# A change to a kernel

A Trainium2 kernel in Tile. Each change is traced through the code before it is run; then its result is given, and at the end why.

## The inputs

From the reference program:

~~~python
kernel_name = 'mk_conv_preact_d2_conv_nchw256_c8e142'
def setup_inputs(seed: int = 0):
    np.random.seed(seed)
    _w = jnp.asarray
    def _rec_inputs():
        import jax
        import jax.numpy as jnp
        _gk = jax.random.key(seed)
        x = -0.0003482 + 1 * jax.random.normal(jax.random.fold_in(_gk, 1), (8, 256, 96, 96), jnp.float32)
        return x
    x = _rec_inputs()
    def _L0_conv_setup():
        import jax, jax.numpy as jnp
        import numpy as np
        NUM_HEADS = 8
        EPS = 1e-12
        def pconv(x, w, b=None):
            y = jnp.einsum('bchw,oc->bohw', x, w)
            if b is not None:
                y = y + b[None, :, None, None]
            return y
        def l2_normalize_lastdim(z):
            n = jnp.sqrt(jnp.sum(jnp.real(z * jnp.conj(z)), axis=-1, keepdims=True))
            return z / jnp.maximum(n, EPS)
        key = jax.random.key(seed)
        ks = jax.random.split(key, 9)
        b, c, h, w = (8, 256, 96, 96)
        scale = 0.02
        x = jax.random.normal(ks[0], (b, c, h, w), dtype=jnp.float32)
        w1 = jax.random.normal(ks[1], (c, c), dtype=jnp.float32) * scale
        b1 = jax.random.normal(ks[2], (c,), dtype=jnp.float32) * scale
        w2 = jax.random.normal(ks[3], (c, c), dtype=jnp.float32) * scale
        b2 = jax.random.normal(ks[4], (c,), dtype=jnp.float32) * scale
        w3 = jax.random.normal(ks[5], (c, c), dtype=jnp.float32) * scale
        b3 = jax.random.normal(ks[6], (c,), dtype=jnp.float32) * scale
        w_out = jax.random.normal(ks[7], (c, c), dtype=jnp.float32) * scale
        temperature = jnp.ones((NUM_HEADS, 1, 1), dtype=jnp.float32)
        return {'x': x, 'w1': w1, 'b1': b1, 'w2': w2, 'b2': b2, 'w3': w3, 'b3': b3, 'w_out': w_out, 'temperature': temperature}
    _L0_conv_all = _L0_conv_setup()
    _L0_conv_in = {k: v for k, v in _L0_conv_all.items() if k in ('w1', 'b1', 'w2', 'b2', 'w3', 'b3', 'w_out', 'temperature', )}
    del _L0_conv_all
    def _L1_conv_setup():
        import jax, jax.numpy as jnp
        import numpy as np
        EPS = 1e-06
        key = jax.random.key(seed)
        ks = jax.random.split(key, 7)
        B, C, H, W = (8, 256, 128, 128)
        ratio = 8
        d = C // ratio
        x = jax.random.normal(ks[0], (B, C, H, W), dtype=jnp.float32)
        Wq = jax.random.normal(ks[1], (d, C), dtype=jnp.float32) * 0.05
        bq = jax.random.normal(ks[2], (d,), dtype=jnp.float32) * 0.05
        Wk = jax.random.normal(ks[3], (d, C), dtype=jnp.float32) * 0.05
        bk = jax.random.normal(ks[4], (d,), dtype=jnp.float32) * 0.05
        Wv = jax.random.normal(ks[5], (C, C), dtype=jnp.float32) * 0.05
        bv = jax.random.normal(ks[6], (C,), dtype=jnp.float32) * 0.05
        return {'x': x, 'Wq': Wq, 'bq': bq, 'Wk': Wk, 'bk': bk, 'Wv': Wv, 'bv': bv}
    _L1_conv_all = _L1_conv_setup()
    _L1_conv_in = {k: v for k, v in _L1_conv_all.items() if k in ('Wq', 'bq', 'Wk', 'bk', 'Wv', 'bv', )}
    del _L1_conv_all
    return {
        "x": x,
        "L0_conv_w1": _L0_conv_in["w1"],
        "L0_conv_b1": _L0_conv_in["b1"],
        "L0_conv_w2": _L0_conv_in["w2"],
        "L0_conv_b2": _L0_conv_in["b2"],
        "L0_conv_w3": _L0_conv_in["w3"],
        "L0_conv_b3": _L0_conv_in["b3"],
        "L0_conv_w_out": _L0_conv_in["w_out"],
        "L0_conv_temperature": _L0_conv_in["temperature"],
        "L1_conv_Wq": _L1_conv_in["Wq"],
        "L1_conv_bq": _L1_conv_in["bq"],
        "L1_conv_Wk": _L1_conv_in["Wk"],
        "L1_conv_bk": _L1_conv_in["bk"],
        "L1_conv_Wv": _L1_conv_in["Wv"],
        "L1_conv_bv": _L1_conv_in["bv"],
    }
~~~

## The kernel

This version passes the check below. Parts that the changes do not touch are left out, as marked.

~~~python
from contextlib import ExitStack
from math import pi, sin
import concourse.bass as bass
import concourse.tile as tile
from concourse import mybir
from concourse.masks import make_identity
from concourse._compat import with_exitstack
F32 = mybir.dt.float32
AF = mybir.ActivationFunctionType
ALU = mybir.AluOpType
AX = mybir.AxisListType
P = 128
KC = 2
HEAD = 32
D = 32
ROWS = 8
TR = 4
NZ = 33
NH = 8
GN_EPS = 1e-5
NORM_EPS = 1e-12
KSUM_EPS = 1e-6
@with_exitstack
def two_layer_kernel(ctx: ExitStack, tc: tile.TileContext, x, w1t, b1, w2t, b2, w3, b3, wot, temp,
                     wqt, bq, wkt, bk, wvt, bv, gavg, gmat, tmat, out):
    nc = tc.nc
    B, C, H, W = x.shape
    HW = H * W
    NT = H // ROWS
    TW = ROWS * W
    CH = 384
    PR = CH // W
    NC = HW // CH
    NB = 4
    NS = NC // NB
    assert C == KC * P and H == W and TW == 2 * CH and NT == 2 * NS and NC == 2 * NT and W <= P and PR == TR
    const = ctx.enter_context(tc.tile_pool(name="const", bufs=1))
    one = ctx.enter_context(tc.tile_pool(name="one", bufs=1))
    two = ctx.enter_context(tc.tile_pool(name="two", bufs=2))
    ring = ctx.enter_context(tc.tile_pool(name="ring", bufs=4))
    psum = ctx.enter_context(tc.tile_pool(name="psum", bufs=5, space=bass.MemoryType.PSUM))
    dram = ctx.enter_context(tc.tile_pool(name="dram", bufs=1, space=bass.MemoryType.DRAM))
    pacc = ctx.enter_context(tc.tile_pool(name="pacc", bufs=3, space=bass.MemoryType.PSUM))
    x_v = x.rearrange("b (k p) h w -> b p k (h w)", p=P)
    out_v = out.rearrange("b (k p) h w -> b p k (h w)", p=P)
    arenas = [const.tile([P, KC, HW], F32, name=f"arena{i}") for i in range(2)]
    def x_of(b):
        return arenas[b % 2]
    def y_of(b):
        return arenas[1 - b % 2]
    def x_col(h):
        if h < H // 2:
            t, r = divmod(h, PR)
        elif h == H // 2:
            t, r = 0, 2 * PR - 1
        else:
            t = (H - h) // PR
            r = 2 * PR - 1 - (H - h) % PR
        return ((NT - 1 - t) * ROWS + r) * W
    def chunk_rows(c):
        t, half = NT - 1 - c // 2, c % 2
        if not half:
            return [(PR * t, PR)]
        return [(H - PR * t - PR + 1, PR)] if t else [(H - PR + 1, PR - 1), (H // 2, 1)]
    def acc_tile(name):
        return pacc.tile([P, 512], F32, tag="acc", name=name)
    def ring_tile(name):
        return ring.tile([P, 6 * C], F32, tag="ring", name=name)
    def ps_tile(name):
        return psum.tile([P, 512], F32, tag="ps", name=name)
    def load_x(b, t):
        for c in (2 * (NT - 1 - t), 2 * (NT - 1 - t) + 1):
            for h, n in chunk_rows(c):
                nc.sync.dma_start(out=x_of(b)[:, :, x_col(h):x_col(h) + n * W], in_=x_v[b, :, :, h * W:(h + n) * W])
# ... lines 75 to 79 left out
    ident = const.tile([P, P], F32, name="ident")
    make_identity(nc, ident)
    ones = const.tile([P, P], F32, name="ones")
    nc.vector.memset(ones, 1.0)
    mask4 = const.tile([P, D + 4], F32, name="mask4")
    nc.vector.memset(mask4, 0.0)
    gsel = const.tile([P, NZ, 4], F32, name="gsel")
    nc.vector.memset(gsel, 0.0)
    esel = const.tile([P, 4], F32, name="esel")
# ... lines 89 to 94 left out
    rep4 = const.tile([P, P], F32, name="rep4")
# ... lines 96 to 98 left out
    sel8 = const.tile([P, 8 * D], F32, name="sel8")
    nc.vector.tensor_copy(sel8.rearrange("p (i d) -> p i d", d=D), rep4[:, 0:8].unsqueeze(2).to_broadcast([P, 8, D]))
    NX = 6
    xT = const.tile([P, NX, 2, C + 2], F32, name="xT")
    nc.vector.memset(xT, 1.0)
    turn = [0, 0]
    def xt_slot(sums=False):
        turn[sums] += 1
        return xT[:, NX - 2 + turn[1] % 2 if sums else turn[0] % (NX - 2)]
    at = const.tile([P, KC, NZ + 3, NH], F32, name="at")
    nc.vector.memset(at, 0.0)
    gavg_sb = const.tile([P, P], F32, name="gavg_sb")
# ... lines 111 to 118 left out
    half = const.tile([P, 1], F32, name="half")
    nc.vector.memset(half, 1.0)
    nc.vector.memset(half[0:W], 0.5 ** 0.5)
    epsb = const.tile([P, 1], F32, name="epsb")
    nc.vector.memset(epsb, GN_EPS)
    wo = const.tile([P, KC, C], F32, name="wo")
    wo_v = wot.rearrange("(n q) o -> q n o", q=HEAD)
    wv = const.tile([P, KC, C], F32, name="wv")
    nc.scalar.dma_start(out=wv, in_=wvt.rearrange("(k p) o -> p k o", p=P))
    wkq0 = const.tile([P, KC, 2, D], F32, name="wkq0")
    for c, v in enumerate((wkt, wqt)):
        nc.scalar.dma_start(out=wkq0[:, :, c, :], in_=v.rearrange("(k p) o -> p k o", p=P))
    b12col = const.tile([P, 4], F32, name="b12col")
    b3col = const.tile([P, KC], F32, name="b3col")
    bkq4 = const.tile([P, 2], F32, name="bkq4")
    tcol = const.tile([P, KC], F32, name="tcol")
# ... lines 135 to 149 left out
    csn = const.tile([P, 3, H], F32, name="csn")
    N = H // 2
# ... lines 152 to 157 left out
    rt = dram.tile([H, 2 * W], F32, name="rt")
# ... lines 159 to 172 left out
    def window(h):
        v = rt[h:h + TR, 1:1 + W]
        return bass.AP(v.tensor, v.offset, [[1, W], [2 * W, TR], [1, W]])
    def stats_chunk(st, b, c):
        for k in range(KC):
            nc.vector.bn_stats(out=st[:, k, c, :], in_=x_of(b)[:, k, c * CH:(c + 1) * CH])
    def new_stats(name):
        return two.tile([P, KC, NC, 6], F32, tag="st", name=name)
    def group_norm(st, name):
        mv = two.tile([P, KC, 2], F32, tag="mv", name=f"mv_{name}")
# ... lines 183 to 189 left out
        dm = two.tile([P, KC], F32, tag="dm", name=f"dm_{name}")
        nc.vector.tensor_sub(dm, mv[:, :, 0], pm[:, 0:KC])
        dv = two.tile([P, KC], F32, tag="dv", name=f"dv_{name}")
        nc.scalar.activation(dv, dm, AF.Square)
        nmean = two.tile([P, KC], F32, tag="nmean", name=f"nmean_{name}")
# ... lines 195 to 197 left out
        sd = two.tile([P, KC], F32, tag="sd", name=f"sd_{name}")
        nc.scalar.activation(sd, pv[:, 0:KC], AF.Sqrt, bias=epsb)
        rstd = two.tile([P, KC], F32, tag="rstd", name=f"rstd_{name}")
        nc.vector.reciprocal(rstd, sd)
        return nmean, rstd, mv, dm
    def image(t):
        return t.rearrange("p k (h w) -> p k h w", w=W)
    def even_odd(b, u):
        nr = PR if u < NT else 1
        t = ring_tile(f"eo_{b}_{u}").rearrange("p (c k n) -> p c k n", c=2, k=KC)
        x_t = image(x_of(b))
        rows = [PR * u + i for i in range(nr)]
        if u in (0, NT):
            parts = [(0, 1)] + ([(1, nr)] if nr > 1 else [])
        else:
            parts = [(0, nr)]
        for lo, hi in parts:
            n = hi - lo
            ra = x_col(rows[lo]) // W
            rp = x_col((H - rows[lo]) % H) // W
            back = slice(rp, rp - n if rp >= n else None, -1)
            for c in range(2):
                eng = nc.vector if u in (0, 1, NT) or b == 0 and u % 2 else nc.gpsimd
                op = (eng.tensor_add, eng.tensor_sub)[c]
                pop = (nc.gpsimd.tensor_add, nc.gpsimd.tensor_sub)[c]
                d = t[:, c, :, 0:nr * W].rearrange("p k (h w) -> p k h w", w=W)
                op(d[:, :, lo:hi, 1:W], x_t[:, :, ra:ra + n, 1:W], x_t[:, :, back, W - 1:0:-1])
                pop(d[:, :, lo:hi, 0:1], x_t[:, :, ra:ra + n, 0:1], x_t[:, :, back, 0:1])
        return t, nr * W
    s0 = {}
    def pair_sums(b):
        st0 = new_stats(f"st0_{b}")
        acc = [acc_tile(f"acc{c}_{b}") for c in range(2)]
        def products(t, np_, first, last):
            for c in range(2):
                for m in range(KC):
                    mm = nc.tensor.matmul(acc[c][:, m * C:m * C + (KC - m) * P], lhsT=t[0:np_, c, m * P:(m + 1) * P],
                                          rhs=t[0:np_, c, m * P:C], start=(first and m == 0), stop=(last and c == 1),
                                          skip_group_check=True)
                    if first and m:
                        tc.keep_in_program_order(mm)
        pending, first = None, True
        us = [*range(NT - 1, -1, -1), NT]
        ahead = even_odd(b, us[0])
        for u in us:
            eo, cols = ahead
            for i in range(0, cols, P):
                if i == 0 and u < NT:
                    ahead = even_odd(b, u - 1 if u else NT)
                np_ = min(P, cols - i)
                pt = ps_tile(f"eoT_{b}_{u}_{i}")
                for c in range(2):
                    for k in range(KC):
                        nc.tensor.transpose(pt[0:np_, c * C + k * P:c * C + (k + 1) * P], eo[:, c, k, i:i + np_], ident)
                t = xt_slot(True)
                weight = half[0:np_] if u in (0, NT) and i == 0 else 1.0
                nc.scalar.activation(t[0:np_, :, 0:C], pt[0:np_, :].rearrange("p (c n) -> p c n", c=2), AF.Copy,
                                     scale=weight)
                if pending is not None:
                    products(*pending, first, False)
                    first = False
                pending = (t, np_)
                if b and u < NT and i:
                    stats_chunk(st0, b, 2 * (NT - 1 - u) + i // P - 1)
                yield
        if not b:
            for c in range(NC):
                stats_chunk(st0, b, c)
        s0[b] = st0, acc, products, pending
    y0 = {}
    m0 = {}
    def attention(b):
        st0, acc, products, pending = s0.pop(b)
# ... lines 271 to 273 left out
        nc.sync.dma_start(out=wl[:, :, 2 * C:3 * C], in_=w3.rearrange("(k p) i -> p k i", p=P))
        w12, w3n = wl[:, :, 0:2 * C], wl[:, :, 2 * C:3 * C]
        nmean, rstd, mv, dm = yield from group_norm(st0, f"a{b}")
        pm = ps_tile(f"mu_{b}")
        for k in range(KC):
            nc.tensor.matmul(pm[0:1, k * P:(k + 1) * P], lhsT=mv[:, k, 0:1], rhs=ident, start=True, stop=True)
        scr = [ring_tile(f"scr{i}_{b}") for i in range(3)]
        mu = scr[0][0:1, 4 * C:6 * C].rearrange("p (c n) -> p c n", c=2)
        nc.vector.tensor_copy(mu[:, 0, :], pm[0:1, 0:C])
        nc.vector.tensor_scalar_mul(mu[:, 1, :], mu[:, 0, :], -2.0 * HW)
        nc.vector.tensor_mul(dm, dm, rstd)
        yield 2
        pb = ps_tile(f"qkm_{b}")
        for k in range(KC):
            nc.tensor.matmul(pb[0:1, :], lhsT=dm[:, k:k + 1], rhs=w12[:, k, :], start=(k == 0), stop=False,
                             skip_group_check=True)
        for k in range(4):
            nc.tensor.matmul(pb[0:1, k * P:(k + 1) * P], lhsT=b12col[:, k:k + 1], rhs=ident, start=False, stop=(k == 3),
                             skip_group_check=True)
        yield 1
        qkm = scr[1][0:1, :].rearrange("p (c n) -> p c n", c=3)
        nc.scalar.copy(qkm[:, 0, :], pb[0:1, :])
        nc.vector.tensor_scalar_mul(qkm[:, 1, :], qkm[:, 0, :], 2.0 * HW)
        nc.vector.tensor_mul(qkm[:, 2, :], qkm[:, 0, :], qkm[:, 1, :])
        for m in range(KC):
            nc.tensor.matmul(acc[0][:, m * C:m * C + (KC - m) * P], lhsT=mu[:, 1, m * P:(m + 1) * P],
                             rhs=mu[:, 0, m * P:C], start=False, stop=False, skip_group_check=True)
        products(*pending, False, True)
        yield 1
        CW = 3 * P
        odd = scr[2][:, 4 * C:4 * C + CW]
        nc.scalar.copy(odd, acc[1][:, 0:CW])
        cov = scr[2][:, 0:4 * C].rearrange("p (c n) -> p c n", c=2)
        nc.vector.tensor_add(cov[:, 0, 0:CW], acc[0][:, 0:CW], odd)
        nc.vector.tensor_sub(cov[:, 1, 0:CW], acc[0][:, 0:CW], odd)
        yield 2
        pt = ps_tile(f"covT_{b}")
        for c in range(2):
            nc.tensor.transpose(pt[:, c * P:(c + 1) * P], cov[:, c, P:2 * P], ident)
# ... lines 313 to 315 left out
        def block(c, k, m):
            i = (0, 1, 3, 2)[2 * k + m] * P
            return cov[:, c, i:i + P]
        yield 2
        prod = scr[0][:, 0:4 * C].rearrange("p (k n) -> p k n", k=KC)
        for m in range(KC):
            pv = ps_tile(f"cw_{b}_{m}")
            for k in range(KC):
                nc.tensor.matmul(pv, lhsT=block(0, k, m), rhs=w12[:, k, :], start=(k == 0), stop=(k == KC - 1))
            nc.vector.scalar_tensor_tensor(prod[:, m, :], in0=pv, scalar=rstd[:, m:m + 1], in1=w12[:, m, :],
                                           op0=ALU.mult, op1=ALU.mult)
            yield 1
        pu = ps_tile(f"cw2_{b}")
        for m in range(KC):
            for k in range(KC):
                nc.tensor.matmul(pu[:, m * C:(m + 1) * C], lhsT=block(1, k, m), rhs=w12[:, k, C:2 * C],
                                 start=(k == 0), stop=(k == KC - 1))
        cw2 = scr[2][:, 4 * C:6 * C].rearrange("p (k n) -> p k n", k=KC)
        for m in range(KC):
            nc.scalar.activation(cw2[:, m, :], pu[:, m * C:(m + 1) * C], AF.Copy, scale=rstd[:, m:m + 1])
        yield 2
        pl = ps_tile(f"lg_{b}")
        lg = [pl[:, m * P:(m + 1) * P] for m in range(KC)]
        for m in range(KC):
            r = slice(m * P, (m + 1) * P)
            for k in range(KC):
                nc.tensor.matmul(lg[m], lhsT=w12[:, k, r], rhs=cw2[:, k, r], start=(k == 0), stop=False)
            nc.tensor.matmul(lg[m], lhsT=qkm[:, 1, r], rhs=qkm[:, 0, C + m * P:C + (m + 1) * P],
                             start=False, stop=True)
            yield 1
        pk = ps_tile(f"ssk_{b}")
        for k in range(KC):
            nc.tensor.matmul(pk[:, 0:C], lhsT=ones, rhs=prod[:, k, C:2 * C], start=(k == 0), stop=False)
        nc.tensor.matmul(pk[:, 0:C], lhsT=ones[0:1, :], rhs=qkm[:, 2, C:2 * C], start=False, stop=True)
        rk = scr[0][:, 4 * C:5 * C]
        nc.scalar.activation(rk, pk[:, 0:C], AF.Sqrt, scale=0.5 * HW)
        nc.vector.tensor_scalar_max(rk, rk, NORM_EPS)
        nc.vector.reciprocal(rk, rk)
        yield 1
        pq = ps_tile(f"ssq_{b}")
        for m in range(KC):
            r = slice(m * P, (m + 1) * P)
            for k in range(KC):
                nc.tensor.matmul(pq[:, m:m + 1], lhsT=prod[:, k, r], rhs=ones[:, 0:1], start=(k == 0), stop=False)
            nc.tensor.matmul(pq[:, m:m + 1], lhsT=qkm[:, 2, r], rhs=ones[0:1, 0:1], start=False, stop=True)
        rq = one.tile([P, KC], F32, tag="rq", name=f"rq_{b}")
        nc.scalar.activation(rq, pq[:, 0:KC], AF.Sqrt, scale=0.5 * HW)
        nc.vector.tensor_scalar_max(rq, rq, NORM_EPS)
        nc.vector.reciprocal(rq, rq)
        nc.vector.scalar_tensor_tensor(rq, in0=rq, scalar=0.5 * HW, in1=tcol, op0=ALU.mult, op1=ALU.mult)
        yield 3
        for m in range(KC):
            l = two.tile([P, HEAD], F32, tag="l", name=f"l_{b}_{m}")
            for j in range(4):
                s = slice(32 * j, 32 * j + 32)
                nc.vector.tensor_mul(l[s, :], lg[m][s, s], rk[s, m * P + 32 * j:m * P + 32 * j + 32])
            nc.vector.tensor_scalar_mul(l, l, rq[:, m:m + 1])
            nmax = two.tile([P, 1], F32, tag="nmax", name=f"nmax_{b}_{m}")
            nc.vector.reduce_max(nmax, l, axis=AX.X, negate=True)
            ssum = two.tile([P, 1], F32, tag="ssum", name=f"ssum_{b}_{m}")
            nc.scalar.activation(l, l, AF.Exp, bias=nmax, accum_out=ssum)
            nc.vector.reciprocal(ssum, ssum)
            sbd = scr[0][:, 5 * C + m * P:5 * C + (m + 1) * P]
            nc.gpsimd.memset(sbd, 0.0)
            for j in range(4):
                s = slice(32 * j, 32 * j + 32)
                nc.vector.tensor_scalar_mul(sbd[s, s], l[s, :], ssum[s, :])
            yield (5, 2)[m]
            pa = ps_tile(f"at_{b}_{m}")
            nc.tensor.matmul(pa[:, 0:4 * NZ], lhsT=sbd, rhs=gsel.rearrange("p n h -> p (n h)"), start=True, stop=True)
            nc.vector.tensor_copy(at[:, m, 0:NZ, 4 * m:4 * m + 4], pa[:, 0:4 * NZ].rearrange("p (n h) -> p n h", h=4))
            nc.vector.tensor_add(at[:, m, 16, 4 * m:4 * m + 4], esel, pa[:, 64:68])
        yield 1
        MZ = (NZ + 3) * NH
        mz = one.tile([P, KC, MZ], F32, tag="wbig", name=f"mz_{b}")
        for k in range(KC):
            pm = ps_tile(f"mz_{b}_{k}")
            for m in range(KC):
                nc.tensor.matmul(pm[:, 0:MZ], lhsT=w3n[:, m, k * P:(k + 1) * P],
                                 rhs=at[:, m].rearrange("p n h -> p (n h)"), start=(m == 0), stop=(m == KC - 1))
            nc.vector.tensor_scalar_mul(mz[:, k, :], pm[:, 0:MZ], rstd[:, k:k + 1])
            yield 1
        m0[b] = mz, nmean
    def columns(t, k, c, j):
        return t[:, k, c * P:(c + 1) * P] if c < 2 else t[:, k, 2 * P:2 * P + 32]
    def blocks(c):
        return [slice(0, P)] if c < 2 else [slice(32 * j, 32 * j + 32) for j in range(4)]
    def rotate(b):
        y = image(y_of(b))
        ys = one.tile([P, KC, H + 1], F32, tag="ys", name=f"ys_{b}")
        def turned(h, xt, tm):
            pu = ps_tile(f"y_{b}_{h}")
            for r in range(2):
                for k in range(KC):
                    o = (r * KC + k) * (W + 1)
                    nc.tensor.matmul(pu[:, o:o + W + 1], lhsT=xt[0:W, r, k * P:(k + 1) * P], rhs=tm[:, h % TR + r, :],
                                     start=True, stop=True)
            src = pu[:, 0:2 * KC * (W + 1)].rearrange("p (r k w) -> p k w r", r=2, k=KC)
            nc.vector.tensor_copy(y[:, :, :, h:h + 2], src[:, :, W - 1::-1, :])
            nc.vector.tensor_copy(ys[:, :, h:h + 2], src[:, :, W, :])
        def load_r(h):
            tm = two.tile([W, TR, W + 1], F32, tag="tm", name=f"tm_{b}_{h}")
            (nc.scalar if b else nc.sync).dma_start(out=tm[:, :, 0:W], in_=window(h))
            nc.gpsimd.tensor_copy(tm[:, :, W:W + 1], csn[0:W, 2, h:h + TR].unsqueeze(2))
            return tm
        pending = None
        last = (0, H // 2, H - TR)
        groups = [*(g for g in range(0, H, TR) if g not in last), *last]
        tm = load_r(groups[0])
        for h in [g + i for g in groups for i in range(0, TR, 2)]:
            pt = ps_tile(f"xr_{b}_{h}")
            for r in range(2):
                o = x_col(h + r)
                for k in range(KC):
                    nc.tensor.transpose(pt[0:W, r * C + k * P:r * C + (k + 1) * P], x_of(b)[:, k, o:o + W], ident)
            xt = xt_slot()
            nc.scalar.copy(xt[0:W, :, 0:C], pt[0:W, :].rearrange("p (r n) -> p r n", r=2))
            if pending is not None:
                turned(*pending)
            if h % TR == 0 and h != groups[-1]:
                ahead = load_r(groups[groups.index(h) + 1])
            pending = (h, xt, tm)
            if h % TR:
                tm = ahead
            yield
        turned(*pending)
        y0[b] = ys
    st1s = {}
    def images(b):
        mz, nmean = m0.pop(b)
        ys = y0.pop(b)
        x, y = x_of(b), y_of(b)
        nc.vector.tensor_copy(ys[:, :, H:H + 1], nmean.unsqueeze(2))
        pg = ps_tile(f"zs_{b}")
        for c in range(3):
            for j, r in enumerate(blocks(c)):
                for k in range(KC):
                    mm = nc.tensor.matmul(pg[r, c * (H + 1):(c + 1) * (H + 1)], lhsT=columns(mz, k, c, j), rhs=ys[:, k, :],
                                          start=(c == 0 and k == 0), stop=False, skip_group_check=True)
                    if c or k:
                        tc.keep_in_program_order(mm)
        atf = at.rearrange("p m n h -> p m (n h)")
        for c in range(3):
            for j, r in enumerate(blocks(c)):
                for k in range(KC):
                    nc.tensor.matmul(pg[r, c * (H + 1) + H:(c + 1) * (H + 1)], lhsT=columns(atf, k, c, j),
                                     rhs=b3col[:, k:k + 1], start=False, stop=(k == KC - 1), skip_group_check=True)
        beta = one.tile([P, 3], F32, tag="beta", name=f"beta_{b}")
        nc.vector.tensor_copy(beta.unsqueeze(2), pg[:, 0:3 * (H + 1)].rearrange("p (c h) -> p c h", c=3)[:, :, H:H + 1])
        sg = one.tile([P, 3, H], F32, tag="sg", name=f"sg_{b}")
        for c in range(3):
            nc.vector.scalar_tensor_tensor(sg[:, c, :], in0=csn[:, 1, :], scalar=beta[:, c:c + 1],
                                           in1=pg[:, c * (H + 1):c * (H + 1) + H], op0=ALU.mult, op1=ALU.add)
        tab = one.tile([P, 5, H], F32, tag="tab", name=f"tab_{b}")
        for i, (c, o, op) in enumerate(((0, 1, ALU.add), (0, 1, ALU.subtract), (1, 0, ALU.subtract), (1, 0, ALU.add))):
            nc.vector.scalar_tensor_tensor(tab[:, i, :], in0=csn[:, 0, :], scalar=beta[:, c:c + 1], in1=sg[:, o, :],
                                           op0=ALU.mult, op1=op)
        nc.vector.tensor_scalar_mul(tab[:, 4, :], csn[:, 0, :], beta[:, 2:3])
        nc.vector.tensor_mul(sg[:, 2, :], sg[:, 2, :], sg[:, 2, :])
        st1 = new_stats(f"st1_{b}")
        def x_chunk(i):
            return 2 * (NT - 1 - i) if i < NT else 2 * (i - NT) + 1
        def apply(out, k, c, j, i):
            o = 0
            for h, n in chunk_rows(x_chunk(i)):
                mm = nc.tensor.matmul(out[:, o:o + n * W], lhsT=columns(mz, k, c, j), rhs=y[:, k, h * W:(h + n) * W],
                                      start=(k == 0 and o == 0), stop=(k == KC - 1), skip_group_check=True)
                if o and k == 0:
                    tc.keep_in_program_order(mm)
                o += n * W
        def project(i, e):
            c = x_chunk(i)
            n = slice(c * CH, (c + 1) * CH)
            for m in range(KC):
                po = acc_tile(f"po_{b}_{i}_{m}")
                for k in range(KC):
                    nc.tensor.matmul(po[:, 0:CH], lhsT=wo[:, k, m * P:(m + 1) * P], rhs=e[:, k, :],
                                     start=(k == 0), stop=(k == KC - 1))
                nc.vector.tensor_add(x[:, m, n], x[:, m, n], po[:, 0:CH])
            stats_chunk(st1, b, c)
        pending = []
        for i in range(NC):
            if i % 4 == 0:
                p16 = ps_tile(f"z16_{b}_{i}")
                for k in range(KC):
                    for j, r in enumerate(blocks(2)):
                        apply(p16[r], k, 2, j, i + j)
                v16 = two.tile([P, CH], F32, tag="v16", name=f"v16_{b}_{i}")
                v3 = v16.rearrange("p (q h) -> p q h", h=H)
                nc.vector.tensor_add(v3, p16[:, 0:CH].rearrange("p (q h) -> p q h", h=H),
                                     tab[:, 4, :].unsqueeze(1).to_broadcast([P, PR, H]))
                nc.scalar.activation(v16, v16, AF.Square)
                nc.gpsimd.tensor_add(v3, v3, sg[:, 2, :].unsqueeze(1).to_broadcast([P, PR, H]))
            if b + 1 < B and i % 2 and 3 <= i <= NT + 1:
                load_x(b + 1, NT - 1 - (i - 3) // 2)
            e = ring_tile(f"e_{b}_{i}").rearrange("p (t n) -> p t n", t=4)
            for c in range(2):
                pz = ps_tile(f"z_{b}_{i}_{c}")
                for k in range(KC):
                    apply(pz, k, c, 0, i)
                nc.vector.tensor_add(
                    e[:, 2 * c:2 * c + 2, :].rearrange("p t (q h) -> p t q h", h=H),
                    pz[:, 0:CH].rearrange("p (q h) -> p q h", h=H).unsqueeze(1).to_broadcast([P, 2, PR, H]),
                    tab[:, 2 * c:2 * c + 2, :].unsqueeze(2).to_broadcast([P, 2, PR, H]))
            nc.scalar.activation(e, e, AF.Square)
            nc.gpsimd.tensor_add(e[:, 0:2, :], e[:, 0:2, :], e[:, 2:4, :])
            nc.scalar.activation(e[:, 0:2, :], e[:, 0:2, :], AF.Sqrt)
            nc.scalar.activation(e[0:NH, 1, :], v16[32 * (i % 4):32 * (i % 4) + NH, :], AF.Sqrt)
            pending.append((i, e))
            if len(pending) > 2:
                project(*pending.pop(0))
        for p in pending:
            yield 1.5
            project(*p)
        st1s[b] = st1
    l1 = {}
    def layer1(b):
# ... lines 533 to 536 left out
        nmean, rstd, _, _ = yield from group_norm(st1, f"b{b}")
        wkq = one.tile([P, KC, 2, D], F32, tag="wkq", name=f"wkq_{b}")
        wvs = one.tile([P, KC, C], F32, tag="wbig", name=f"wvs_{b}")
        for k in range(KC):
            nc.vector.tensor_scalar_mul(wkq[:, k], wkq0[:, k], rstd[:, k:k + 1])
        pb = ps_tile(f"l1b_{b}")
# ... lines 543 to 547 left out
        bkqs = one.tile([P, 2], F32, tag="bkqs", name=f"bkqs_{b}")
# ... lines 549 to 551 left out
        def kq(c, s):
            k, i = ((s // 2, s % 2) if s < 4 else (0, s - 2)) if c == 0 else ((1, s + 2) if s < 4 else (0, s))
            o = HW - NS * CH + i * CH
            return y_of(b)[:, k, o:o + CH]
# ... lines 556 to 580 left out
        def softplus(c, s):
            n = slice(s * CH, (s + 1) * CH)
            z, e = kq(c, s), ex[:, c, n]
            u = two.tile([P, CH], F32, tag="v16", name=f"spu_{b}_{c}_{s}")
            nc.vector.tensor_scalar_add(u, e, 1.0)
            nc.vector.scalar_tensor_tensor(e, in0=u, scalar=1.0, in1=e, op0=ALU.subtract, op1=ALU.subtract)
            nc.scalar.activation(u, u, AF.Ln, bias=zero)
            nc.vector.tensor_sub(z, z, e)
            nc.vector.tensor_add(z, z, u)
        kx = acc_tile(f"kx_{b}")
        def add_kx(i, xt, kT):
            for j in range(NB):
                nc.tensor.matmul(kx[32 * j:32 * j + 32, 0:C + 1], lhsT=kT[:, 32 * j:32 * j + 32],
                                 rhs=xt[j // 2][:, j % 2, 0:C + 1], start=(i == 0), stop=(i == NS * CH // P - 1))
# ... lines 595 to 631 left out
        pt = ps_tile(f"kxT_{b}")
# ... lines 633 to 635 left out
        ksum = one.tile([P, 1], F32, tag="ksum", name=f"ksum_{b}")
        nc.vector.tensor_copy(ksum, pt[:, C:C + 1])
        kse = one.tile([P, 1], F32, tag="kse", name=f"kse_{b}")
# ... lines 639 to 644 left out
        pd = ps_tile(f"den_{b}")
        for t in range(2):
            for g in range(4):
                nc.tensor.matmul(pd[32 * g:32 * g + 32, 0:CH], lhsT=kse4[:, 4 - 4 * t:4 - 4 * t + 32],
                                 rhs=kq(1, 4 * t + g if 4 * t + g < NS else g), start=(t == 0), stop=(t == 1))
        rec = two.tile([P, CH], F32, tag="v16", name=f"rec_{b}")
        nc.vector.reciprocal(rec, pd[:, 0:CH])
        pa = ps_tile(f"am_{b}")
        for k in range(KC):
            nc.tensor.matmul(pa[:, 0:C], lhsT=kxT[:, k, :], rhs=wvs[:, k, :], start=(k == 0), stop=(k == KC - 1))
        am = own[:, 3 * C + 4:4 * C + 4]
        nc.vector.scalar_tensor_tensor(am, in0=bvs, scalar=ksum, in1=pa[:, 0:C], op0=ALU.mult, op1=ALU.add)
        yield 1
        l1[b] = x, kq, rec, am
    def output(b, x, kq, rec, am):
        def normalize(s):
            t, g = divmod(s, 4)
            pd = acc_tile(f"rec_{b}_{s}")
            nc.tensor.matmul(pd[:, 0:CH], lhsT=sel8[32 * g:32 * g + 32, t * P:(t + 1) * P], rhs=rec[32 * g:32 * g + 32],
                             start=True, stop=True)
            nc.vector.tensor_mul(kq(1, s), kq(1, s), pd[:, 0:CH])
        normalize(0)
        for s in range(NS):
            if s + 1 < NS:
                normalize(s + 1)
            for m in range(KC):
                po = []
                for j in range(NB):
                    ps = ps_tile(f"o_{b}_{s}_{m}_{j}")
                    jj = slice(32 * j, 32 * j + 32)
                    nc.tensor.matmul(ps[:, 0:CH], lhsT=am[jj, m * P:(m + 1) * P], rhs=kq(1, s)[jj], start=True, stop=True)
                    po.append(ps)
                for j in range(NB):
                    r = slice((NB * s + j) * CH, (NB * s + j + 1) * CH)
                    if j < NB - 1:
                        nc.vector.tensor_add(x[:, m, r], x[:, m, r], po[j][:, 0:CH])
                    else:
                        t = two.tile([P, CH], F32, tag="v16", name=f"po_{b}_{s}_{m}_{j}")
                        nc.scalar.copy(t, po[j][:, 0:CH])
                        nc.gpsimd.tensor_add(x[:, m, r], x[:, m, r], t)
                yield 1
            if b + 1 < B and s in (1, NS - 1):
                load_x(b + 1, NT // 4 - 2 - s // 2 // 2)
            for j in range(NB):
                for h, n_ in chunk_rows(NB * s + j):
                    nc.sync.dma_start(out=out_v[b, :, :, h * W:(h + n_) * W], in_=x[:, :, x_col(h):x_col(h) + n_ * W])
    def weave(stage, other):
        due = 0
        for n in stage:
            due += n
            while due >= 1:
                next(other, None)
                due -= 1
    def finish(stage):
        for _ in stage:
            pass
    finish(pair_sums(0))
    turns = rotate(0)
    for b in range(B):
        with tc.manual_schedule(engines={mybir.EngineType.PE}):
            weave(attention(b), turns)
        finish(turns)
        sums = pair_sums(b + 1) if b + 1 < B else iter(())
        weave(images(b), sums)
        weave(layer1(b), sums)
        with tc.manual_schedule(engines={mybir.EngineType.PE, mybir.EngineType.DVE, mybir.EngineType.Pool, mybir.EngineType.SP}):
            weave(output(b, *l1.pop(b)), sums)
            if b + 1 < B:
                turns = rotate(b + 1)
                finish(sums)
_OUT = ((8, 256, 96, 96), 'float32')
def kernel(x, L0_conv_w1, L0_conv_b1, L0_conv_w2, L0_conv_b2, L0_conv_w3, L0_conv_b3, L0_conv_w_out,
# ... lines 717 to 722 left out
    def t(a):
        return _np.ascontiguousarray(_np.asarray(a).T)
# ... lines 725 to 745 left out
    for name, a in ins:
        a = _np.ascontiguousarray(a)
        arrays[f"in_{name}_dram"] = a
        args.append(nc.dram_tensor(f"in_{name}_dram", a.shape, _mybir.dt.from_np(a.dtype),
                                   kind="ExternalInput").ap())
    shape, dtype = _OUT
    args.append(nc.dram_tensor("out_0_dram", shape, _mybir.dt.from_np(_np.dtype(dtype)),
# ... lines 753 to 758 left out
~~~

## The check

Each version is built for the chip and then run in the instruction-level simulator with its race detector on. The run must end, and the outputs must be finite and agree with the reference within bounds. A version can fail by a data race, a semaphore race, a deadlock, NaN or inf, wrong values, a read of memory that it has not written, or a refusal by the build. The simulator fills memory that was never written with NaN and refuses most reads of bytes that still belong to an earlier tile. Tile gives a tile its slot at its first write; tiles of one tag take their slots in the order in which the code first writes them, while other ready work may be reordered; a deadlock over slots is found when the kernel is built. The race detector takes semaphore waits and drains, with what follows from them, as order. Queue order serves between TensorE's matmuls and transposes, except in the row-tile case below; on another engine it does not order a compute instruction's write after an earlier compute instruction's read, whatever the distance. It also counts as data races, when nothing orders them, two engines on one PSUM bank and 32-partition quadrant, reads included; two matmuls from different row tiles of one tiling mode into one bank and quadrant; and two Pool instructions in which different Q7 cores both read or both write the same 16 partitions, the cores being counted from each operand's start partition. A wait on an engine's compute instruction covers its earlier compute instructions. Most reads of SBUF or PSUM bytes last written under another tensor's name are refused, padding included.

## Change 1, to the kernel above

~~~diff
--- before.py
+++ after.py
@@ -37,6 +37,7 @@
     const = ctx.enter_context(tc.tile_pool(name="const", bufs=1))
     one = ctx.enter_context(tc.tile_pool(name="one", bufs=1))
     two = ctx.enter_context(tc.tile_pool(name="two", bufs=2))
+    four = ctx.enter_context(tc.tile_pool(name="four", bufs=4))
     ring = ctx.enter_context(tc.tile_pool(name="ring", bufs=4))
     psum = ctx.enter_context(tc.tile_pool(name="psum", bufs=5, space=bass.MemoryType.PSUM))
     dram = ctx.enter_context(tc.tile_pool(name="dram", bufs=1, space=bass.MemoryType.DRAM))
@@ -238,12 +239,13 @@
                         tc.keep_in_program_order(mm)
         pending, first = None, True
         us = [*range(NT - 1, -1, -1), NT]
-        ahead = even_odd(b, us[0])
-        for u in us:
-            eo, cols = ahead
+        ahead = [even_odd(b, us.pop(0))]
+        for u in range(NT - 1, -2, -1):
+            u %= NT + 1
+            eo, cols = ahead.pop(0)
             for i in range(0, cols, P):
-                if i == 0 and u < NT:
-                    ahead = even_odd(b, u - 1 if u else NT)
+                while i == 0 and us and len(ahead) < (2 if b and u in (NT - 3, NT - 4) else 1):
+                    ahead.append(even_odd(b, us.pop(0)))
                 np_ = min(P, cols - i)
                 pt = ps_tile(f"eoT_{b}_{u}_{i}")
                 for c in range(2):
@@ -285,16 +287,20 @@
         yield 2
         pb = ps_tile(f"qkm_{b}")
         for k in range(KC):
-            nc.tensor.matmul(pb[0:1, :], lhsT=dm[:, k:k + 1], rhs=w12[:, k, :], start=(k == 0), stop=False,
-                             skip_group_check=True)
-        for k in range(4):
-            nc.tensor.matmul(pb[0:1, k * P:(k + 1) * P], lhsT=b12col[:, k:k + 1], rhs=ident, start=False, stop=(k == 3),
-                             skip_group_check=True)
+            for m in range(KC):
+                nc.tensor.matmul(pb[32 * m:32 * m + 1, 0:2 * P], lhsT=dm[:, k:k + 1],
+                                 rhs=w12[:, k, :].rearrange("p (c n) -> p c n", c=2)[:, :, m * P:(m + 1) * P],
+                                 start=(k == 0), stop=False, skip_group_check=True)
+        for c in range(2):
+            for m in range(KC):
+                nc.tensor.matmul(pb[32 * m:32 * m + 1, c * P:(c + 1) * P], lhsT=b12col[:, KC * c + m:KC * c + m + 1],
+                                 rhs=ident, start=False, stop=(c == 1), skip_group_check=True)
         yield 1
-        qkm = scr[1][0:1, :].rearrange("p (c n) -> p c n", c=3)
-        nc.scalar.copy(qkm[:, 0, :], pb[0:1, :])
-        nc.vector.tensor_scalar_mul(qkm[:, 1, :], qkm[:, 0, :], 2.0 * HW)
-        nc.vector.tensor_mul(qkm[:, 2, :], qkm[:, 0, :], qkm[:, 1, :])
+        qkm = [scr[1][32 * m:32 * m + 1, 0:6 * P].rearrange("p (i c n) -> p i c n", i=3, c=2) for m in range(KC)]
+        for m in range(KC):
+            nc.scalar.copy(qkm[m][:, 0], pb[32 * m:32 * m + 1, 0:2 * P].rearrange("p (c n) -> p c n", c=2))
+            nc.vector.tensor_scalar_mul(qkm[m][:, 1], qkm[m][:, 0], 2.0 * HW)
+            nc.vector.tensor_mul(qkm[m][:, 2], qkm[m][:, 0], qkm[m][:, 1])
         for m in range(KC):
             nc.tensor.matmul(acc[0][:, m * C:m * C + (KC - m) * P], lhsT=mu[:, 1, m * P:(m + 1) * P],
                              rhs=mu[:, 0, m * P:C], start=False, stop=False, skip_group_check=True)
@@ -324,6 +330,9 @@
                 nc.tensor.matmul(pv, lhsT=block(0, k, m), rhs=w12[:, k, :], start=(k == 0), stop=(k == KC - 1))
             nc.vector.scalar_tensor_tensor(prod[:, m, :], in0=pv, scalar=rstd[:, m:m + 1], in1=w12[:, m, :],
                                            op0=ALU.mult, op1=ALU.mult)
+            r = slice(32 * m, 32 * m + 1)
+            part = prod[r, 0, :].rearrange("p (c n) -> p c n", c=2)[:, :, m * P:(m + 1) * P]
+            nc.vector.tensor_add(part, part, qkm[m][:, 2])
             yield 1
         pu = ps_tile(f"cw2_{b}")
         for m in range(KC):
@@ -340,13 +349,11 @@
             r = slice(m * P, (m + 1) * P)
             for k in range(KC):
                 nc.tensor.matmul(lg[m], lhsT=w12[:, k, r], rhs=cw2[:, k, r], start=(k == 0), stop=False)
-            nc.tensor.matmul(lg[m], lhsT=qkm[:, 1, r], rhs=qkm[:, 0, C + m * P:C + (m + 1) * P],
-                             start=False, stop=True)
+            nc.tensor.matmul(lg[m], lhsT=qkm[m][:, 1, 0], rhs=qkm[m][:, 0, 1], start=False, stop=True)
             yield 1
         pk = ps_tile(f"ssk_{b}")
         for k in range(KC):
-            nc.tensor.matmul(pk[:, 0:C], lhsT=ones, rhs=prod[:, k, C:2 * C], start=(k == 0), stop=False)
-        nc.tensor.matmul(pk[:, 0:C], lhsT=ones[0:1, :], rhs=qkm[:, 2, C:2 * C], start=False, stop=True)
+            nc.tensor.matmul(pk[:, 0:C], lhsT=ones, rhs=prod[:, k, C:2 * C], start=(k == 0), stop=(k == KC - 1))
         rk = scr[0][:, 4 * C:5 * C]
         nc.scalar.activation(rk, pk[:, 0:C], AF.Sqrt, scale=0.5 * HW)
         nc.vector.tensor_scalar_max(rk, rk, NORM_EPS)
@@ -356,8 +363,7 @@
         for m in range(KC):
             r = slice(m * P, (m + 1) * P)
             for k in range(KC):
-                nc.tensor.matmul(pq[:, m:m + 1], lhsT=prod[:, k, r], rhs=ones[:, 0:1], start=(k == 0), stop=False)
-            nc.tensor.matmul(pq[:, m:m + 1], lhsT=qkm[:, 2, r], rhs=ones[0:1, 0:1], start=False, stop=True)
+                nc.tensor.matmul(pq[:, m:m + 1], lhsT=prod[:, k, r], rhs=ones[:, 0:1], start=(k == 0), stop=(k == KC - 1))
         rq = one.tile([P, KC], F32, tag="rq", name=f"rq_{b}")
         nc.scalar.activation(rq, pq[:, 0:KC], AF.Sqrt, scale=0.5 * HW)
         nc.vector.tensor_scalar_max(rq, rq, NORM_EPS)
@@ -386,6 +392,16 @@
             nc.vector.tensor_copy(at[:, m, 0:NZ, 4 * m:4 * m + 4], pa[:, 0:4 * NZ].rearrange("p (n h) -> p n h", h=4))
             nc.vector.tensor_add(at[:, m, 16, 4 * m:4 * m + 4], esel, pa[:, 64:68])
         yield 1
+        pg = ps_tile(f"b3_{b}")
+        atf = at.rearrange("p m n h -> p m (n h)")
+        for c in range(3):
+            for j, r in enumerate(blocks(c)):
+                for k in range(KC):
+                    nc.tensor.matmul(pg[r, c:c + 1], lhsT=columns(atf, k, c, j), rhs=b3col[:, k:k + 1],
+                                     start=(c == 0 and k == 0), stop=(k == KC - 1), skip_group_check=True)
+        beta = one.tile([P, 3], F32, tag="beta", name=f"beta_{b}")
+        nc.vector.tensor_copy(beta, pg[:, 0:3])
+        yield 1
         MZ = (NZ + 3) * NH
         mz = one.tile([P, KC, MZ], F32, tag="wbig", name=f"mz_{b}")
         for k in range(KC):
@@ -395,7 +411,7 @@
                                  rhs=at[:, m].rearrange("p n h -> p (n h)"), start=(m == 0), stop=(m == KC - 1))
             nc.vector.tensor_scalar_mul(mz[:, k, :], pm[:, 0:MZ], rstd[:, k:k + 1])
             yield 1
-        m0[b] = mz, nmean
+        m0[b] = mz, nmean, beta
     def columns(t, k, c, j):
         return t[:, k, c * P:(c + 1) * P] if c < 2 else t[:, k, 2 * P:2 * P + 32]
     def blocks(c):
@@ -403,46 +419,53 @@
     def rotate(b):
         y = image(y_of(b))
         ys = one.tile([P, KC, H + 1], F32, tag="ys", name=f"ys_{b}")
-        def turned(h, xt, tm):
-            pu = ps_tile(f"y_{b}_{h}")
-            for r in range(2):
-                for k in range(KC):
-                    o = (r * KC + k) * (W + 1)
-                    nc.tensor.matmul(pu[:, o:o + W + 1], lhsT=xt[0:W, r, k * P:(k + 1) * P], rhs=tm[:, h % TR + r, :],
-                                     start=True, stop=True)
-            src = pu[:, 0:2 * KC * (W + 1)].rearrange("p (r k w) -> p k w r", r=2, k=KC)
-            nc.vector.tensor_copy(y[:, :, :, h:h + 2], src[:, :, W - 1::-1, :])
-            nc.vector.tensor_copy(ys[:, :, h:h + 2], src[:, :, W, :])
         def load_r(h):
-            tm = two.tile([W, TR, W + 1], F32, tag="tm", name=f"tm_{b}_{h}")
+            tm = four.tile([W, TR, W + 1], F32, tag="tm", name=f"tm_{b}_{h}")
             (nc.scalar if b else nc.sync).dma_start(out=tm[:, :, 0:W], in_=window(h))
             nc.gpsimd.tensor_copy(tm[:, :, W:W + 1], csn[0:W, 2, h:h + TR].unsqueeze(2))
             return tm
-        pending = None
+        def step(h, turned):
+            if h is not None:
+                pt = ps_tile(f"xr_{b}_{h}")
+            if turned is not None:
+                g, gt, tm = turned
+                pu = ps_tile(f"y_{b}_{g}")
+            for r in range(2):
+                for k in range(KC):
+                    if h is not None:
+                        o = x_col(h + r)
+                        nc.tensor.transpose(pt[0:W, r * C + k * P:r * C + (k + 1) * P], x_of(b)[:, k, o:o + W], ident)
+                    if turned is not None:
+                        o = (r * KC + k) * (W + 1)
+                        nc.tensor.matmul(pu[:, o:o + W + 1], lhsT=gt[0:W, r, k * P:(k + 1) * P], rhs=tm[:, g % TR + r, :],
+                                         start=True, stop=True)
+            if turned is not None:
+                src = pu[:, 0:2 * KC * (W + 1)].rearrange("p (r k w) -> p k w r", r=2, k=KC)
+                nc.vector.tensor_copy(y[:, :, :, g:g + 2], src[:, :, W - 1::-1, :])
+                nc.vector.tensor_copy(ys[:, :, g:g + 2], src[:, :, W, :])
+            if h is not None:
+                xt = xt_slot()
+                nc.scalar.copy(xt[0:W, :, 0:C], pt[0:W, :].rearrange("p (r n) -> p r n", r=2))
+                return xt
         last = (0, H // 2, H - TR)
         groups = [*(g for g in range(0, H, TR) if g not in last), *last]
-        tm = load_r(groups[0])
+        tms = [load_r(g) for g in groups[0:2]]
+        pending = []
         for h in [g + i for g in groups for i in range(0, TR, 2)]:
-            pt = ps_tile(f"xr_{b}_{h}")
-            for r in range(2):
-                o = x_col(h + r)
-                for k in range(KC):
-                    nc.tensor.transpose(pt[0:W, r * C + k * P:r * C + (k + 1) * P], x_of(b)[:, k, o:o + W], ident)
-            xt = xt_slot()
-            nc.scalar.copy(xt[0:W, :, 0:C], pt[0:W, :].rearrange("p (r n) -> p r n", r=2))
-            if pending is not None:
-                turned(*pending)
-            if h % TR == 0 and h != groups[-1]:
-                ahead = load_r(groups[groups.index(h) + 1])
-            pending = (h, xt, tm)
-            if h % TR:
-                tm = ahead
+            if h % TR == 0:
+                i = groups.index(h)
+                tm = tms.pop(0)
+                if i + 2 < len(groups):
+                    tms.append(load_r(groups[i + 2]))
+            xt = step(h, pending.pop(0) if len(pending) == 2 else None)
+            pending.append((h, xt, tm))
             yield
-        turned(*pending)
+        for p in pending:
+            step(None, p)
         y0[b] = ys
     st1s = {}
     def images(b):
-        mz, nmean = m0.pop(b)
+        mz, nmean, beta = m0.pop(b)
         ys = y0.pop(b)
         x, y = x_of(b), y_of(b)
         nc.vector.tensor_copy(ys[:, :, H:H + 1], nmean.unsqueeze(2))
@@ -451,27 +474,22 @@
             for j, r in enumerate(blocks(c)):
                 for k in range(KC):
                     mm = nc.tensor.matmul(pg[r, c * (H + 1):(c + 1) * (H + 1)], lhsT=columns(mz, k, c, j), rhs=ys[:, k, :],
-                                          start=(c == 0 and k == 0), stop=False, skip_group_check=True)
+                                          start=(c == 0 and k == 0), stop=(k == KC - 1), skip_group_check=True)
                     if c or k:
                         tc.keep_in_program_order(mm)
-        atf = at.rearrange("p m n h -> p m (n h)")
+        nc.vector.tensor_add(beta.unsqueeze(2), beta.unsqueeze(2),
+                             pg[:, 0:3 * (H + 1)].rearrange("p (c h) -> p c h", c=3)[:, :, H:H + 1])
+        sg = [xT[:, 1, 1, 0:H], xT[:, 1, 1, H:2 * H], xT[:, 2, 0, 0:H]]
         for c in range(3):
-            for j, r in enumerate(blocks(c)):
-                for k in range(KC):
-                    nc.tensor.matmul(pg[r, c * (H + 1) + H:(c + 1) * (H + 1)], lhsT=columns(atf, k, c, j),
-                                     rhs=b3col[:, k:k + 1], start=False, stop=(k == KC - 1), skip_group_check=True)
-        beta = one.tile([P, 3], F32, tag="beta", name=f"beta_{b}")
-        nc.vector.tensor_copy(beta.unsqueeze(2), pg[:, 0:3 * (H + 1)].rearrange("p (c h) -> p c h", c=3)[:, :, H:H + 1])
-        sg = one.tile([P, 3, H], F32, tag="sg", name=f"sg_{b}")
-        for c in range(3):
-            nc.vector.scalar_tensor_tensor(sg[:, c, :], in0=csn[:, 1, :], scalar=beta[:, c:c + 1],
+            nc.vector.scalar_tensor_tensor(sg[c], in0=csn[:, 1, :], scalar=beta[:, c:c + 1],
                                            in1=pg[:, c * (H + 1):c * (H + 1) + H], op0=ALU.mult, op1=ALU.add)
-        tab = one.tile([P, 5, H], F32, tag="tab", name=f"tab_{b}")
+        tab = [xT[:, 0, c, 0:2 * H].rearrange("p (t h) -> p t h", t=2) for c in range(2)]
+        tab16 = xT[:, 1, 0, 0:H]
         for i, (c, o, op) in enumerate(((0, 1, ALU.add), (0, 1, ALU.subtract), (1, 0, ALU.subtract), (1, 0, ALU.add))):
-            nc.vector.scalar_tensor_tensor(tab[:, i, :], in0=csn[:, 0, :], scalar=beta[:, c:c + 1], in1=sg[:, o, :],
+            nc.vector.scalar_tensor_tensor(tab[i // 2][:, i % 2, :], in0=csn[:, 0, :], scalar=beta[:, c:c + 1], in1=sg[o],
                                            op0=ALU.mult, op1=op)
-        nc.vector.tensor_scalar_mul(tab[:, 4, :], csn[:, 0, :], beta[:, 2:3])
-        nc.vector.tensor_mul(sg[:, 2, :], sg[:, 2, :], sg[:, 2, :])
+        nc.vector.tensor_scalar_mul(tab16, csn[:, 0, :], beta[:, 2:3])
+        nc.vector.tensor_mul(sg[2], sg[2], sg[2])
         st1 = new_stats(f"st1_{b}")
         def x_chunk(i):
             return 2 * (NT - 1 - i) if i < NT else 2 * (i - NT) + 1
@@ -503,9 +521,9 @@
                 v16 = two.tile([P, CH], F32, tag="v16", name=f"v16_{b}_{i}")
                 v3 = v16.rearrange("p (q h) -> p q h", h=H)
                 nc.vector.tensor_add(v3, p16[:, 0:CH].rearrange("p (q h) -> p q h", h=H),
-                                     tab[:, 4, :].unsqueeze(1).to_broadcast([P, PR, H]))
+                                     tab16.unsqueeze(1).to_broadcast([P, PR, H]))
                 nc.scalar.activation(v16, v16, AF.Square)
-                nc.gpsimd.tensor_add(v3, v3, sg[:, 2, :].unsqueeze(1).to_broadcast([P, PR, H]))
+                nc.gpsimd.tensor_add(v3, v3, sg[2].unsqueeze(1).to_broadcast([P, PR, H]))
             if b + 1 < B and i % 2 and 3 <= i <= NT + 1:
                 load_x(b + 1, NT - 1 - (i - 3) // 2)
             e = ring_tile(f"e_{b}_{i}").rearrange("p (t n) -> p t n", t=4)
@@ -516,7 +534,7 @@
                 nc.vector.tensor_add(
                     e[:, 2 * c:2 * c + 2, :].rearrange("p t (q h) -> p t q h", h=H),
                     pz[:, 0:CH].rearrange("p (q h) -> p q h", h=H).unsqueeze(1).to_broadcast([P, 2, PR, H]),
-                    tab[:, 2 * c:2 * c + 2, :].unsqueeze(2).to_broadcast([P, 2, PR, H]))
+                    tab[c].unsqueeze(2).to_broadcast([P, 2, PR, H]))
             nc.scalar.activation(e, e, AF.Square)
             nc.gpsimd.tensor_add(e[:, 0:2, :], e[:, 0:2, :], e[:, 2:4, :])
             nc.scalar.activation(e[:, 0:2, :], e[:, 0:2, :], AF.Sqrt)
@@ -659,14 +677,16 @@
     def output(b, x, kq, rec, am):
         def normalize(s):
             t, g = divmod(s, 4)
-            pd = acc_tile(f"rec_{b}_{s}")
+            pd = ps_tile(f"rec_{b}_{s}")
             nc.tensor.matmul(pd[:, 0:CH], lhsT=sel8[32 * g:32 * g + 32, t * P:(t + 1) * P], rhs=rec[32 * g:32 * g + 32],
                              start=True, stop=True)
             nc.vector.tensor_mul(kq(1, s), kq(1, s), pd[:, 0:CH])
-        normalize(0)
+        for s in range(4):
+            normalize(s)
+        yield 1
+        for s in range(4, NS):
+            normalize(s)
         for s in range(NS):
-            if s + 1 < NS:
-                normalize(s + 1)
             for m in range(KC):
                 po = []
                 for j in range(NB):
@@ -703,7 +723,7 @@
     for b in range(B):
         with tc.manual_schedule(engines={mybir.EngineType.PE}):
             weave(attention(b), turns)
-        finish(turns)
+            finish(turns)
         sums = pair_sums(b + 1) if b + 1 < B else iter(())
         weave(images(b), sums)
         weave(layer1(b), sums)
~~~

### Trace

1. Hunks in order.
- New pool `four`, bufs=4, for tag `tm`.
- `pair_sums`: `ahead` becomes a list, two deep at u = 9, 8 when b > 0; tag `ring`.
- `qkm`: `pb` rows at partitions 0 and 32; `qkm[m]` in `scr[1]` at partition 32m.
- `prod` rows 0 and 32 receive `qkm[m][:, 2]`.
- `lg[m]`: closing matmul takes `qkm[m]` operands; bank `pl`.
- `pk`, `pq` lose their K=1 matmuls.
- `b3` product moves to `attention`, new `ps` tile, `beta`.
- `rotate`: `step` merges transposes and turned matmuls, lag 2, `tm` two ahead.
- `images`: `sg`, `tab` move into `xT` slots 0 to 2.
- `output`: `normalize` uses `ps`, all done up front.
- `finish(turns)` moves inside the PE manual schedule.

2. SBUF. `tm` is 4·97·4 = 1552 B. Four slots of 1568 B (padded to 32 B) replace two, +3136 B. `sg` (1152 B) and `tab` (1920 B) leave `one`, −3072 B. The net growth is tens of bytes; the total cannot be formed with lines left out.

3. `pair_sums` order. NT = 12. `range(11, -2, -1)` with `u %= 13` gives 11..0, then 12, the old order. `us` pops in that order, so `ahead.pop(0)` matches u. At u = 11 and 10 one tile is ahead. At u = 9 two are appended (8, 7). At u = 8 tile 7 remains and 6 is appended. At u = 7 tile 6 remains and nothing is appended. At u = 0, 12 is appended.

4. Do the ring slots suffice? `images` yields only twice (1.5 each), which advances three steps, all of u = 11. At that point `e_22`, `e_23`, `eo_11`, `eo_10` fill four slots, as before. u = 9 and 8 fall later, with three `eo` tiles live plus whatever `layer1` holds. Those `layer1` lines are left out, so the count is open. Tile 8 is also built earlier relative to `load_x(b + 1, ...)` in `output`: `NT // 4 - 2 - s // 2 // 2` loads t = 1 at s = 1 and t = 0 at s = 5. Tiles 9 to 6 read t = 9 to 6, loaded in `images` (i = 3..13 gives t = 11..6). t = 6 is loaded at i = 13, before any step of `sums`.

5. `qkm` values. `pb[32m, 0:256]` = dm · w12 columns (c, m·128..). `start=(k == 0)` fires for m = 0 and m = 1. The Trainium skill, "PSUM — Partial Sum Buffer", says a start clears bits only over the quadrants written; partitions 0 and 32 are different quadrants, so each group survives. The bias column index KC·c + m equals the old k for output columns c·256 + m·128. All these matmuls have K = 128 from partition 0, so they differ in column tile only. `qkm[m]` is 768 floats of a 1536-float row, written [0], [1], [2] before use. ScalarE reads `pb` alone.

6. `part`. `prod[32m, 0, (c, m·128..)]` gets `qkm[m][:, 2]`. `prod[:, 0, :]` is written in trip m = 0, before both adds. Both inputs start at partition 32m. `pk` and `pq` sum over all partitions and k, so the term enters once per column, and the dropped K=1 matmuls are replaced with equal values.

7. `lg`. `pl` is one tile of 512 floats, one bank; `lg[0]` is columns 0:128 and `lg[1]` columns 128:256, each over all 128 partitions. The PE sequence into `pl` is:
- m = 0: two K=128 matmuls, then `matmul(lg[0], lhsT=qkm[0][:, 1, 0], rhs=qkm[0][:, 0, 1])` with K = 1 and operands at partition 0.
- m = 1: two K=128 matmuls, then the same with `qkm[1]` at partition 32.

The values match the old q·2HW times k slices. The Trainium skill, "TensorE: Matmul & The Clock Gate", ties the row tile to the operands' start partition. The two closing matmuls are therefore row tiles 0 and 32 of one tiling mode (32 rows by 128 columns). Before the change both took `qkm` from partition 0.

8. Does anything order them by semaphore? Tile gives these two TensorE writes into `pl` queue order only, and the check does not accept queue order across row tiles of one tiling mode. One semaphore chain that would serve has another engine wait on the first closing matmul or a later PE instruction, and PE wait on that engine before the second.
- The operands of m = 1 (`w12`, `cw2`, `qkm[1]`) were produced before the m = 0 matmuls. The first reader of `pl` comes later, in the softmax loop.
- `yield 1` between the two trips runs one `step` of `rotate`: four transposes and four turned matmuls. Its waits are on the `xT` copy from two steps back, on `tm`, and on `ps` slot releases.
- All those producers depend on PE work issued before the m = 0 closing matmul. The copies that read this step's `pt` and `pu` do follow it, but no m = 1 matmul waits on them, because `pl` already has its slot.

No chain appears in the printed lines. With PE under `manual_schedule`, the order is fixed as written, so the pair recurs in every batch, first at b = 0.

9. `b3` tile. c = 0, k = 0 starts all four quadrants. Later columns find clear bits and overwrite, then add at k = 1. There is no `keep_in_program_order`, but the PE schedule is manual here. `at` is complete before it. In `images`, `beta` adds column H of `pg`, which gives the old sum.

10. `step`. `ps` slots: `pt` and `pu` per step, while `pl` is held across yields; five slots cover `pl`, `pt`, `pu`, `pk` or `pa`. `xt_slot()` cycles through four slots with lag 2, and the read of slot n−2 precedes the write of slot n. For `tm`, at group i the live tiles are i−1, i, i+1, i+2, four slots. Tile i−2 was last read during group i−1's second step. The turned matmuls and transposes start at partition 0 and go to different banks.

11. `xT` aliases. `tab`, `tab16` and `sg` occupy disjoint ranges of slots 0 to 2, at columns under 192, so column C keeps its ones. The tensor name is `xT`, and `finish(turns)` precedes the writes. `pair_sums` uses slots 4 and 5. The `layer1` writers of slots 0 to 3 are left out.

12. `normalize(0..3)` uses row tiles 0, 32, 64, 96, each into its own `ps` tile. s = 4 takes the fifth slot. s = 5 reuses a slot after its VectorE read, a semaphore wait.

13. Weighing. The values and indices close in steps 3, 5, 6, 9, 10 and 11. The ring count of step 4 is open on unseen lines and would show as a build deadlock, which is possible but not shown. Step 8 shows two matmuls of different row tiles writing bank `pl` with only queue order between them. The forecast is a data race in `attention(0)`.

Verdict before the run: it fails with a data race (chance of passing: 27 in 100).

### Result

The version failed with a data race.

~~~text
PsumBankConflict: PSUM bank conflict (core 0): PE WRITE(lg_0_1067) and the earlier PE WRITE(lg_0_1067) both use PSUM bank 0, partitions 0-31, and nothing orders them: the earlier instruction is PE instruction #438 and engine PE is only synchronized with PE instructions through #427. PSUM collision: two Tensor Engine matmuls from different row tiles (stationary operands at SBUF partitions 0 and 32, tiling mode 32x128) write the same PSUM bank quadrant (partitions 0-127 and 0-127) without ordering. The PE array runs different row tiles of one tiling mode concurrently; on trn2 this is NRT error 1004 (PSUM_COLLISION) at 4 or more fp32 columns per matmul and silently wrong sums at 1-2 columns.
Prior Instruction I-1070 :  PE Matmult out=[dt.float32@lg_0_1067_set:[[512, 128], [1, 128]]] in=[dt.float32@scr1_0_841_set+128:[[1536, 1], [1, 128]], dt.float32@scr1_0_841_set+256:[[1536, 1], [1, 128]]] start_tensor_calc=False stop_tensor_calc=True tile_size=(32, 128) tile_position=(0, 0) 
Current Instruction I-1086 :  PE Matmult out=[dt.float32@lg_0_1067_set+128:[[512, 128], [1, 128]]] in=[dt.float32@scr1_0_841_set+49280:[[1536, 1], [1, 128]], dt.float32@scr1_0_841_set+49408:[[1536, 1], [1, 128]]] start_tensor_calc=False stop_tensor_calc=True tile_size=(32, 128) tile_position=(32, 0) 
~~~

## Trying a fix

Step 8 found this. I-1070 and I-1086 are the closing matmuls of m = 0 and m = 1, with `qkm[0]` at row tile 0 and `qkm[1]` (offset 49280 = 32·1536 + 128) at 32. PE #438 exceeds the synchronized #427. Each product needs its own bank.

~~~diff
--- before.py
+++ after.py
@@ -344,6 +344,5 @@
             nc.scalar.activation(cw2[:, m, :], pu[:, m * C:(m + 1) * C], AF.Copy, scale=rstd[:, m:m + 1])
         yield 2
-        pl = ps_tile(f"lg_{b}")
-        lg = [pl[:, m * P:(m + 1) * P] for m in range(KC)]
+        lg = [acc_tile(f"lg{m}_{b}")[:, 0:P] for m in range(KC)]
         for m in range(KC):
             r = slice(m * P, (m + 1) * P)
~~~

Two live `acc` tiles never share a bank, so row tiles 0 and 32 no longer meet. `acc[0]` and `acc[1]` end at `cov`, and `pair_sums(b + 1)` starts after attention, so two of three slots suffice; `ps` loses one long-lived tile. The failed version was built, so the ring passed the slot check. A race hidden behind the first, in left-out `layer1` lines or the `xT` aliases, is the main risk. Chance of passing: 80 in 100.

The patched version passed the check.

The run confirms that separate `acc` tiles remove the conflict and that the version passes in the simulator, though it was not run on a chip. This cures the fault: the two row tiles no longer share a bank. It keeps every hunk of the change and gives up only two `acc` slots until the softmax reads. "Each product needs its own bank" is too strong, since a semaphore wait between the two matmuls would also serve.

## Why change 1 failed

The rule comes from the Trainium skill, "PSUM — Partial Sum Buffer": different row tiles may not access one bank at once, and software must synchronize them. Disjoint columns do not help. In the earlier kernel the shared `pl` was safe because both closing matmuls read `qkm` from partition 0, one row tile, where queue order serves. In the check the pair has no order, although other matmuls are queued between them. If such a pair overlaps on a chip, 128 columns is the error 1004 case.

The trace in hindsight. Steps 7 and 8 decided it, and both hold.

Step 12 says "s = 4 takes the fifth slot". For every batch but the last this is likely false. The `yield 1` after `normalize(3)` advances `sums`, which likely still has steps left, and its `ps_tile(f"eoT_{b}_{u}_{i}")` then comes before `normalize(4)`. The tile of s = 4 is then the sixth of these `ps` tiles and needs a released slot. This does not bear on the failure, and the patched version keeps that hunk.

Step 4 says that tile 8 is built earlier. This is false: both versions build `even_odd(b, 8)` at u = 9. For b > 0 the tiles built earlier are 7, now at u = 9, and 6, now at u = 8. Their rows are loaded in `images` before any step of `sums`, so this does no harm.

Steps 4 and 11 rested on left-out `layer1` lines, and step 2 could not form the total. The patched version keeps those hunks unchanged, so the ring count, the SBUF space and the `xT` aliases pass the check together, not each tested alone.

To carry over. When a change moves the operands of a small-K matmul to another start partition (0, 32, 64, 96), list every matmul of that tiling mode that writes the same PSUM tile. Two row tiles of one tiling mode in one bank and quadrant need order between them, such as a semaphore wait or an explicit drain, or separate tiles, even at disjoint columns.
